# A change to a kernel

A Trainium2 kernel in raw Bass. Each change is traced through the code before it is run; then its result is given, and at the end why.

## The kernel

This version passes the check below. Parts that the changes do not touch are left out, as marked.

~~~python
from contextlib import ExitStack
from concourse import mybir
F32 = mybir.dt.float32
F32R = mybir.dt.float32r
ALU = mybir.AluOpType
ACT = mybir.ActivationFunctionType
AX_X = mybir.AxisListType.X
P = 128
D = 256
DK = D // P
S = 256
IT = S // P
# ... lines 13 to 16 left out
HALF = PAIRS // 2
BEGUN = 4
WHOLE = 3
FF_WHOLE = 2
STARTING, TURNING = 6, 4
LOADING, FF_LOADING = 12, 12
# ... lines 23 to 28 stand in the diff
NB = P // BLK
ROWS = 2 * IT
BANKS = 4
MOVES = 16 * NB
STAGES = 3
EPS = 1e-5
SCALE = DH ** -0.5
DFF = 4 * D
FT = DFF // P
WCOLS = 2048
QUARTER = WCOLS // 4
FILL, START, SECOND = ("nxt",), ("cur", "nxt"), ("prv", "cur", "nxt")
STEADY, LAST, DRAIN = ("old", "prv", "cur", "nxt"), ("old", "prv", "cur"), ("old", "prv")
LEFT, RIGHT = slice(0, DH), slice(DH, 2 * DH)
# ... lines 43 to 60 stand in the diff
    return isinstance(b, int) and b < WHOLE
def user_before(t, unit, batches):
    place = [u for u, _ in ORDER].index(unit)
    while not isinstance(t, int) or t >= -1:
        place -= 1
        if place < 0:
            place, t = place + len(ORDER), t - 1
        u, part = ORDER[place]
        if bank_of(u) != bank_of(unit):
            continue
        b = batch_of(t, part)
        if not isinstance(t, int):
            if u != ("x",):
                return u, b
        elif t >= -1 and 0 <= b < batches and (u != ("x",) or by_tensor(b)):
            return u, b
    return None
def units_of(t, n, parts):
    units = [(u, part) for u, part in STEP_UNITS[n] if part in parts and (u != ("x",) or by_tensor(t + 1))]
    early = [(("v", 0, 0), "cur")]
    if parts == FILL:
        return [user for user in units if user[0] != ("qk", 2)]
    if parts == START:
        return [(("qk", 2), "cur")] + units if n == 0 else early if n == 1 else [user for user in units if user not in early]
# ... lines 85 to 87 left out
def batch_of(t, part):
    return {"old": t - 2, "prv": t - 1, "cur": t, "nxt": t + 1}[part]
def at_least(eng, sem, value):
    if not (isinstance(value, int) and value <= 0):
        eng.wait_ge(sem, value)
def over_batches(eng, batches, iteration):
    iteration(0, START, 0)
# ... lines 95 to 101 left out
PIECES = (("qk", 0), ("qk", 2), ("qk", 4), ("v", 0), ("qk", 6), ("v", 1), ("wo", 0), ("wo", 1))
QUERIES = (0, 1, 2, 4)
OUTPUT = (6, 7)
def columns(piece):
    kind, i = piece
    if kind == "qk":
        return (0, 1), slice(i * P, (i + 2) * P)
    if kind == "v":
        return (2,), slice(i * HALF * P, (i + 1) * HALF * P)
    return (3,), None
def columns_of(w, piece, slot):
    _, cols = columns(piece)
    if cols is None:
        return w[:, slot, piece[1] * DA:(piece[1] + 1) * DA]
    return w[:, slot, :].rearrange("p (k n) -> p k n", k=DK)[:, :, cols]
def block_kernel(nc, x, ctx, ln1_g, ln1_b, ln2_g, ln2_b, ln3_g, ln3_b, sa_wq, sa_wk, sa_wv, sa_wo, sa_bo,
                 ca_wq, ca_wk, ca_wv, ca_wo, ca_bo, ff_w1, ff_b1, ff_w2, ff_b2, out):
    B = x.shape[0]
    DC = ca_wk.shape[0]
    stack = ExitStack()
    with stack:
        def sb(name, shape, dt=F32):
            return stack.enter_context(nc.sbuf_tensor(name, shape, dt))
# ... lines 125 to 128 left out
        x_sa = nc.dram_tensor("x_sa_dram", (B, S, D), F32).ap()
        x_ca = nc.dram_tensor("x_ca_dram", (B, S, D), F32).ap()
        rows_t = nc.dram_tensor("rows_t_dram", (DK, P, S), F32).ap()
        s_ps = psum("s_ps", [P, 2, 2, IT * S])
        unit_ps = psum("unit_ps", [P, BANKS, 2 * S])
# ... lines 134 to 140 left out
        ident = sb("ident", [P, P])
# ... lines 142 to 145 left out
        ctx_in = sb("ctx_in", [P, DK, S])
# ... lines 147 to 151 left out
        var_eps = sb("var_eps", [P, IT])
        rstd = sb("rstd", [P, IT])
        neg_mean = sb("neg_mean", [P, IT])
        ln_shift = sb("ln_shift", [P, IT])
        zero = sb("zero", [P, IT])
# ... lines 157 to 165 stand in the diff
        row_sum = sb("row_sum", [P, RING, 2 * IT])
        row_inv = sb("row_inv", [P, RING, 2 * IT])
        blocks = sb("blocks", [P, 2, NB, 2, IT * ROWS * BLK])
        pT = sb("pT", [P, STEPS, NB, 2, IT * ROWS * BLK])
        hid = probs[:, 0, 0:2, :]
        sb("before_attended", [P, 16])
        a_hi = sb("a_hi", [P, PAIRS, S], F32R)
        a_lo = sb("a_lo", [P, PAIRS, S], F32R)
# ... lines 174 to 176 left out
        rows_hi_at, rows_lo_at = SHIFTED_ROWS, SHIFTED_ROWS + 2 * DK * S
        hid_hi_at = rows_lo_at + 2 * DK * S + 64
        hid_lo_at = hid_hi_at + FT * S
        ff_rows_hi = transposed[:, rows_hi_at:rows_hi_at + 2 * DK * S].rearrange("p (o k s) -> p o k s", o=2, k=DK)
        ff_rows_lo = transposed[:, rows_lo_at:rows_lo_at + 2 * DK * S].rearrange("p (o k s) -> p o k s", o=2, k=DK)
        hid_hi = transposed[:, hid_hi_at:hid_hi_at + FT * S].rearrange("p (m s) -> p m s", m=FT)
        hid_lo = transposed[:, hid_lo_at:hid_lo_at + FT * S].rearrange("p (m s) -> p m s", m=FT)
        ff_w1_lo = w_lo[:].rearrange("p s n -> p (s n)")[:, SHIFTED_W1:SHIFTED_W1 + DK * WCOLS].rearrange(
            "p (k n) -> p k n", k=DK)
        ff_w2_hi = qk[:, SHIFTED_W2:SHIFTED_W2 + WCOLS]
        ff_w2_lo = qk[:, SHIFTED_W2 + WCOLS:SHIFTED_W2 + 2 * WCOLS]
        row_blocks = sb("row_blocks", [P, DK * NB, IT * BLK])
        rows_in = sb("rows_in", [P, DK, S])
# ... lines 190 to 204 left out
        class NormSemaphores:
            def __init__(self, name):
# ... lines 207 to 219 left out
                self.x_lo = sem(f"{name}_x_lo")
# ... lines 221 to 227 left out
        class Attention(NormSemaphores):
            def __init__(self, name):
# ... lines 230 to 232 left out
                self.ctx_lo = sem(f"{name}_ctx_lo")
                self.h_done = sem(f"{name}_h_done")
                self.qk_full = sem(f"{name}_qk_full")
                self.qk_hi = sem(f"{name}_qk_hi")
                self.qk_lo = sem(f"{name}_qk_lo")
                self.v_full = sem(f"{name}_v_full")
                self.v_done = sem(f"{name}_v_done")
# ... lines 240 to 250 left out
            def bank_free(self, eng, t, unit):
                user = user_before(t, unit, 2 * B)
                if user:
                    (kind, *rest), b = user
                    if kind == "qk":
                        at_least(eng, self.qk_lo, b * PAIRS + rest[0] + 1)
                    elif kind == "v":
                        at_least(eng, self.v_done, b * 4 + 2 * rest[0] + rest[1] + 1)
                    elif kind == "wo":
                        at_least(eng, self.wo_done, b * 2 + rest[0] + 1)
                    elif kind == "a":
                        at_least(eng, self.a_lo_done, b * STEPS + rest[0] + 1)
                    else:
                        at_least(eng, self.h_done, b + 1)
# ... lines 265 to 278 left out
        at = Attention("at")
        ff = FeedForwardPass("ff", 2, x_ca)
        TOTAL = 2 * B
        def pass_of(b, home):
            return home if not isinstance(b, int) else sa if b < B else ca
# ... lines 284 to 322 left out
        def piece_done(eng, ph, piece):
            i = PIECES.index(piece)
            eng.wait_ge(w_lo_done[i], (1 if ph is sa else 2) * len(columns(piece)[0]))
# ... lines 326 to 340 left out
            return "nxt" in parts and not by_tensor(t + 1)
# ... lines 342 to 347 left out
        def f32(a):
            return a.bitcast(F32)
# ... lines 350 to 354 left out
        def _(sp):
            def load_piece(i):
                for slot in columns(PIECES[i])[0]:
                    w = sa.weights[slot].rearrange("(k p) n -> p k n", p=P)
                    _, cols = columns(PIECES[i])
                    sp.dma_start(columns_of(w_stage, PIECES[i], slot), w[:, :, cols]).then_inc(piece_ld[i], 16)
# ... lines 361 to 370 left out
            def load_cross_weight(slot, quarter):
# ... lines 372 to 374 left out
                cols = slice(quarter * QUARTER, (quarter + 1) * QUARTER)
                k, part = quarter // 2, slice(quarter % 2 * QUARTER, (quarter % 2 + 1) * QUARTER)
                if w.shape[0] == DC and k:
                    sp.dma_start(w_stage[LEFT, slot, cols], w[P:, part]).then_inc(ca_ld, 16)
                    sp.dma_start(w_stage[RIGHT, slot, cols], w[P:, part]).then_inc(ca_ld, 16)
                else:
                    sp.dma_start(w_stage[:, slot, cols], w[k * P:(k + 1) * P, part]).then_inc(ca_ld, 16)
            def load_ff_weight(k, quarter):
                w, cols = ff_weights[k], slice(quarter * QUARTER, (quarter + 1) * QUARTER)
                if (k, quarter) == (0, 0):
                    wait_remainders(2)
                if len(w.shape) == 3:
                    rows = w.shape[1] // 4
                    sp.dma_start(w_stage[:, k, cols].rearrange("p (k n) -> p k n", k=rows),
                                 w[:, quarter * rows:(quarter + 1) * rows, :]).then_inc(ff_ld[k], 16)
                else:
                    sp.dma_start(w_stage[:, k, cols], w[:, cols]).then_inc(ff_ld[k], 16)
            def in_register(value):
                return value if isinstance(value, int) else sp.to_reg(value)
            def load_rows(b, rows):
# ... lines 395 to 397 left out
                sp.dma_start(x_ln[:], rows).then_inc(ff.x_ld, 16)
# ... lines 399 to 408 left out
            def load_context(ph, b):
                at_least(sp, at.ctx_lo, 2 * (b - ph.first))
                sp.dma_start(ctx_in[:], ctx[b - ph.first].rearrange("(k p) s -> p k s", p=P)).then_inc(at.ctx_ld, 16)
# ... lines 412 to 419 left out
            def store_output(b, home):
                ph = pass_of(b, home)
                sp.wait_ge(at.wo_done, 2 * b + 2)
                sp.dma_start(tiles(ph.x_to[b - ph.first]), x_out[:]).then_inc(at.stored, 16)
            def attention_iteration(t, parts, home):
# ... lines 425 to 431 left out
                for n in range(STEPS):
# ... lines 433 to 436 left out
                    if n == 3 and "cur" in parts:
                        ph = pass_of(t, home)
                        at_least(sp, at.xrb_done, t)
                        sp.dma_start(x_res[:], tiles(ph.x_in[t - ph.first])).then_inc(at.res_ld, 16)
# ... lines 441 to 454 left out
                    if n == 3 and isinstance(t, int) and t in (0, B):
                        load_output_weight(sa if t == 0 else ca, 0 if t == 0 else 1)
                    if n == 0 and isinstance(t, int) and t == 1:
# ... lines 458 to 468 left out
            for i, b in enumerate((sa_bo, ca_bo, ff_b2)):
                sp.dma_start(out_bias[:, i, :], b.unsqueeze(0).broadcast_to([P, D])).then_inc(param_ld, 16)
            over_attention(sp, attention_iteration, LOADS_FROM + LOADING, FF_LOADS_FROM + FF_LOADING)
            def iteration(t, parts, _parity):
                if by_blocks(t, parts):
                    store_row_blocks(ff, t + 1, FF_WHOLE)
                if "prv" in parts:
# ... lines 476 to 479 left out
                if "cur" in parts and parts != START:
# ... lines 481 to 488 left out
        def _(pe):
            def three(a_hi, a_lo, b_hi, b_lo):
                return [(a_hi, b_hi), (a_hi, b_lo), (a_lo, b_hi)]
            def product(dst, terms, start=True, stop=True):
                for n, (a, b) in enumerate(terms):
                    last = nc.tensor.matmul(dst, a, b, start=start and n == 0, stop=stop and n == len(terms) - 1)
                return last
            def scores(t, m):
                g = t * PAIRS + m
                r = m % RING
                pe.wait_ge(at.qk_lo, g + 1)
                at_least(pe, at.exp_done, g - 1)
                for it in range(IT):
# ... lines 502 to 509 stand in the diff
                pe.wait_ge(*landed(b, n, home))
                pe.wait_ge(at.v_done, 4 * b + (2 if n < STEPS // 2 else 4))
                for i in range(2):
                    p = pT[:, n, :, i, :].rearrange("p a (j h i c) -> p j h i a c", j=IT, h=2, i=IT)
                    for jt in range(IT):
                        for hd, part in enumerate((LEFT, RIGHT)):
                            last = nc.tensor.matmul(o[part, i * S:(i + 1) * S], v_f[:, jt, 2 * (2 * n + i) + hd, :],
                                                    p[:, jt, hd], start=jt == 0, stop=jt == IT - 1)
                last.then_inc(at.o_full, 1)
            def projection(slot, cols, side, tokens):
                terms = []
                for k in range(DK):
                    w = slice(k * DA + cols.start, k * DA + cols.stop)
                    if side == 1 and k == DK - 1:
                        terms += [(w_hi[:, slot, w], hT_hi[:, side, k, tokens]), (w_lo[:, slot, w], hT_hi[:, side, k, tokens])]
                    else:
                        terms += three(w_hi[:, slot, w], w_lo[:, slot, w], hT_hi[:, side, k, tokens], hT_lo[:, side, k, tokens])
                return terms
            def project_out(b, half, it, home):
                ph = pass_of(b, home)
                bank = unit_ps[:, bank_of(("wo", half)), :]
                if it == 0:
                    if isinstance(b, int) and b == ph.first:
                        piece_done(pe, ph, ("wo", half))
                    pe.wait_ge(at.a_lo_done, b * STEPS + 2 * half + 2)
                rows = slice(it * P, (it + 1) * P)
                last = product(bank[:, it * D:(it + 1) * D],
                               [term for m in range(half * HALF, (half + 1) * HALF)
                                for term in three(a_hi[:, m, rows], a_lo[:, m, rows], w_hi[:, 3, m * D:(m + 1) * D],
# ... lines 539 to 544 stand in the diff
                first = isinstance(b, int) and b == ph.first
# ... lines 546 to 561 stand in the diff
                        piece_done(pe, ph, ("v", c))
                    rows = slice(jt * P, (jt + 1) * P)
                    cols = slice(c * HALF * P, (c + 1) * HALF * P)
                    product(bank, [(h, w) for w, h in projection(2, cols, ph.kv, rows)]).then_inc(at.v_full, 1)
                elif unit[0] == "wo":
                    for it in range(IT):
                        project_out(b, unit[1], it, home)
                elif unit[0] == "a":
                    attend(b, unit[1], home)
                else:
                    pe.wait_ge(at.ln_done, b + 1)
                    for k in range(DK):
                        for it in range(IT):
                            last = nc.tensor.transpose(bank[:, k * S + it * P:k * S + (it + 1) * P],
                                                       x_n[:, it, k * P:(k + 1) * P], ident[:])
                    last.then_inc(at.x_full, 1)
            def hidden(t, m, parity):
                g = t * FT + m
                if m == 0:
                    pe.wait_ge(ff.x_lo, t + 1)
                at_least(pe, ff.hid_done, g - 3)
                for half in range(2):
                    cols = slice(half * DFF + m * P, half * DFF + (m + 1) * P)
                    last = product(s_ps[:, m % 4 // 2, m % 2, half * S:(half + 1) * S],
                                   [term for k in range(DK) for term in three(w_hi[:, k, cols], ff_w1_lo[:, k, cols],
                                                                              ff_rows_hi[:, parity, k, :],
                                                                              ff_rows_lo[:, parity, k, :])])
                last.then_inc(ff.p_full, 1)
            def down(b, m):
# ... lines 591 to 597 stand in the diff
                                   start=m == 0, stop=m == FT - 1)
                    if m == FT - 1:
                        last.then_inc(ff.w2_full, 1)
            def transpose_rows(b, bank):
                pe.wait_ge(ff.ln_done, b + 1)
                for k in range(DK):
                    for it in range(IT):
                        last = nc.tensor.transpose(bank[:, k * S + it * P:k * S + (it + 1) * P],
                                                   x_n[:, it, k * P:(k + 1) * P], ident[:])
                last.then_inc(ff.x_full, 1)
            def end_attention():
                last = TOTAL - 1
                pe.wait_ge(at.wo_done, 2 * last - 1)
                for it in range(IT):
                    project_out(last, 0, it, ca)
# ... lines 613 to 615 left out
                attend(last, 3, ca)
                hidden(0, BEGUN - 1, 0)
                for it in range(IT):
                    project_out(last, 1, it, ca)
            def begin_end(t):
                at.bank_free(pe, t + 1, ("wo", 1))
                for it in range(IT):
# ... lines 623 to 631 stand in the diff
            def attention_iteration(t, parts, home):
                if parts == DRAIN:
                    end_attention()
                    return
                for n in range(STEPS):
                    if "cur" in parts:
                        scores(t, 2 * n)
# ... lines 639 to 650 stand in the diff
                    if n == 2 and parts == FILL:
                        keep_busy(WARM_AGAIN)
                    if n == 3 and parts == LAST:
                        begin_end(t)
            def keep_busy(times):
                for _ in range(times):
                    nc.tensor.transpose(unit_ps[:, 3, 0:P], ident[:], ident[:])
            pe.wait_ge(const_ready, 4)
            keep_busy(WARM)
            over_attention(pe, attention_iteration)
            def iteration(t, parts, parity):
                for m in range(FT):
                    if "cur" in parts and not (parts == START and m < BEGUN):
                        hidden(t, m, parity)
                    if m == BEGUN + 1 and parts == START:
                        pe.wait_ge(at.wo_done, 2 * TOTAL)
                        transpose_rows(1, unit_ps[:, TURNED, :])
                    if m < 2 and "prv" in parts:
                        down(t - 1, m + FT - 2)
                    if m == BEGUN and parts == START:
                        pe.wait_ge(at.wo_done, 2 * TOTAL - 1)
                        pe.wait_ge(ff_w2_split, 1)
                    if "cur" in parts:
                        for d in {4: (0,), 5: (1,), 6: (2, 3), 7: (4, 5)}.get(m, ()) if parts == START else (m - 2,) if m >= 2 else ():
# ... lines 675 to 677 left out
        def _(act):
            def split_piece(p):
                i = p % len(PIECES)
                act.wait_ge(piece_ld[i], 16 * (2 if p >= len(PIECES) and i in OUTPUT else len(columns(PIECES[i])[0])))
                if p >= len(PIECES):
                    act.wait_ge(ca_ld, 16 * 16)
                    kind, j = PIECES[i]
                    if kind == "qk":
                        act.wait_ge(at.qk_full, (B - 1) * PAIRS + j + 2)
# ... lines 687 to 697 left out
            def load_rows(sems, ph, b):
# ... lines 699 to 704 left out
                rows = ph.x_in[0 if sems is ff else b - ph.first]
                whole = sems is ff or by_tensor(b)
                act.dma_start(x_ln[:], tiles(rows) if whole else rows.rearrange("(p i) d -> p i d", i=IT)).then_inc(sems.x_ld, 16)
            def normalise(sems, b):
                act.wait_ge(sems.x_ld, 16 * (b + 1))
                act.wait_ge(sems.rstd_ready, b + 1)
                whole = sems is ff or by_tensor(b)
# ... lines 712 to 716 left out
                for it in range(IT):
                    op = nc.scalar.activation(shuffled(x_n[:, it, :]) if whole else x_n[:, it, :],
                                              straight(x_ln[:, it, :]) if whole else x_ln[:, it, :], ACT.Identity,
                                              bias=ln_shift[:, it:it + 1], scale=rstd[:, it:it + 1])
                op.then_inc(sems.ln_done, 1)
            def scale_rows(b, home):
                g = pass_of(b, home).norm
                act.wait_ge(at.rows_ld, 16 * (b - WHOLE + 1))
                if isinstance(b, int) and b == ca.first:
                    act.wait_ge(rows_scaled, 2)
                act.wait_ge(at.x_lo, b)
# ... lines 728 to 732 left out
            def exponentials(t, m):
                act.wait_ge(at.max_done, t * PAIRS + m + 1)
                at_least(act, at.blocks_done, t * PAIRS + m - 1)
                for r in range(ROWS):
                    scored = s_ps[:, m % 2, r // IT, r % IT * S:(r % IT + 1) * S]
                    op = nc.scalar.activation(probs[:, m % 2, r, :].rearrange("p (j b c) -> p j b c", j=IT, c=BLK),
                                              scored.rearrange("p (j c b) -> p j b c", j=IT, c=BLK),
                                              ACT.Exp, bias=neg_max[:, m % RING, r:r + 1],
                                              accum_out=row_sum[:, m % RING, r:r + 1])
                op.then_inc(at.exp_done, 1)
            def attended_hi(b, n):
# ... lines 744 to 746 left out
                nc.scalar.copy(a_hi[:, 2 * n:2 * n + 2, :],
                               attended_bank(b, n).rearrange("p (i s) -> p i s", i=2)).then_inc(at.a_hi_done, 1)
            def split_rows(b, free):
                if free:
                    at_least(act, at.qk_full, b * PAIRS)
                else:
                    at_least(act, at.v_full, 4 * b)
                act.wait_ge(at.h_done, b + 1)
                nc.scalar.copy(hT_hi[:, 0, :, :], hT[:]).then_inc(at.x_hi, 1)
            def split_context(b):
                at_least(act, at.v_full, 4 * b)
                act.wait_ge(at.ctx_ld, 16 * (b - ca.first + 1))
                at_least(act, at.ctx_lo, 2 * (b - ca.first))
                nc.scalar.copy(hT_hi[:, 1, :, :], ctx_in[:]).then_inc(at.ctx_hi, 1)
            def split_unit(t, unit, part):
                b = batch_of(t, part)
# ... lines 763 to 769 stand in the diff
                    act.wait_ge(at.v_full, 4 * b + 2 * c + jt + 1)
                    at_least(act, at.o_full, b * STEPS - 2 + 2 * c)
                    nc.scalar.copy(v_f[:, jt, c * PAIRS:(c + 1) * PAIRS, :],
                                   bank.rearrange("p (h d) -> p h d", d=DH)).then_inc(at.v_done, 1)
            def gelu(t, m):
# ... lines 775 to 777 left out
                nc.scalar.activation(gate[:, m % 2, :], s_ps[:, m % 4 // 2, m % 2, S:2 * S], ACT.Gelu,
                                     bias=b1_col[:, FT + m:FT + m + 1]).then_inc(ff.gate_done, 1)
            def hidden_hi(t, m):
                act.wait_ge(ff.hid_done, t * FT + m + 1)
                nc.scalar.copy(hid_hi[:, m, :], hid[:, m % 2, :]).then_inc(ff.u_hi, 1)
            def rows_hi(b, side):
                act.wait_ge(ff.h_done, b + 1)
                nc.scalar.copy(ff_rows_hi[:, side, :, :], hT[:]).then_inc(ff.x_hi, 1)
            def end_attention():
                last = TOTAL - 1
                rows_hi(0, 0)
                attended_hi(last, 1)
                attended_hi(last, 2)
# ... lines 791 to 795 left out
                attended_hi(last, 3)
            def attention_iteration(t, parts, home):
# ... lines 798 to 803 left out
                in_context = parts != FILL and pass_of(t, home).has_ctx
                to_context = "nxt" in parts and pass_of(t + 1, home).has_ctx
                def apply_norms(n):
                    for sems, _, b, _, m in norms(t, parts, home):
                        if n == m:
                            if sems is ff:
                                act.wait_ge(at.row_blocks, TOTAL - WHOLE)
# ... lines 811 to 817 stand in the diff
                        split_rows(t + 1, False)
                    for p in hi_first(t, n):
                        split_piece(p)
                    if n == 3 and parts == LAST:
                        act.wait_ge(at.qk_full, TOTAL * PAIRS)
                        split_ff_weight(0)
                    if "cur" in parts:
                        exponentials(t, 2 * n)
                    if n == 1 and "prv" in parts:
                        attended_hi(t - 1, 0)
                    for user in early:
                        split_unit(t, *user)
                    if "cur" in parts:
                        exponentials(t, 2 * n + 1)
# ... lines 832 to 843 stand in the diff
                        if user[0] == ("qk", 7) and in_context and "nxt" in parts:
                            split_rows(t + 1, True)
                    if parts not in (SECOND, STEADY):
                        apply_norms(n)
                    if n == 2 and parts == SECOND:
# ... lines 849 to 862 left out
            def iteration(t, parts, parity):
                for m in range(FT):
                    if "cur" in parts and not (parts == START and m < 2):
# ... lines 866 to 870 left out
                    if "nxt" in parts and m == (FT - 2 if parts == START else FT - 3):
# ... lines 872 to 874 left out
        def _(dve):
            def split_queries(p):
                dve.wait_ge(w_hi_done, p + 1)
                nc.vector.scalar_tensor_tensor(columns_of(w_lo, PIECES[p], 0), columns_of(w_stage, PIECES[p], 0), SCALE,
                                               f32(columns_of(w_hi, PIECES[p], 0)), ALU.mult,
                                               ALU.subtract).then_inc(w_lo_done[p], 1)
            def split_ff_weight(k):
                dve.wait_ge(ff_hi_done, k + 1)
                nc.vector.tensor_tensor(ff_w1_lo[:, k, :], w_stage[:, k, :], f32(w_hi[:, k, :]), ALU.subtract).then_inc(ff_lo_done, 1)
            def norm_statistics(ph, b):
                dve.wait_ge(ph.x_ld, 16 * (b + 1))
                for it in range(IT):
                    op = nc.vector.bn_stats(bn[:, it, :], x_ln[:, it, :])
                op.then_inc(ph.bn_done, 1)
            def norm_moments(ph):
                for it in range(IT):
                    op = nc.vector.bn_aggr(mean_var[:, it, :], bn[:, it, :])
                op.then_inc(ph.stats_done, 1)
            def normalise(ph, b):
                whole = isinstance(b, int) and b < FF_WHOLE
                dve.wait_ge(ph.stats_done, b + 1)
                dve.wait_ge(ph.rstd_ready, b + 1)
                for it in range(IT):
                    op = nc.vector.tensor_scalar(shuffled(x_n[:, it, :]) if whole else x_n[:, it, :],
                                                 straight(x_ln[:, it, :]) if whole else x_ln[:, it, :],
                                                 mean_var[:, it, 0:1], rstd[:, it:it + 1], ALU.subtract, ALU.mult)
# ... lines 901 to 908 left out
            def maxima(t, m):
                dve.wait_ge(at.s_full, t * PAIRS + m + 1)
                nc.vector.tensor_reduce(neg_max[:, m % RING, :], s_ps[:, m % 2, :, :].rearrange("p h (i j) -> p (h i) j", j=S),
                                        AX_X, ALU.max, negate=True).then_inc(at.max_done, 1)
            def invert_sums(t, m):
                dve.wait_ge(at.exp_done, t * PAIRS + m + 1)
                nc.vector.reciprocal(row_inv[:, m % RING, :], row_sum[:, m % RING, :]).then_inc(at.inv_done, 1)
            def transpose_blocks(t, m, home):
# ... lines 917 to 919 left out
                if m % 2 == 0 and not (isinstance(b, int) and b < 0):
                    dve.wait_ge(*landed(b, k, home))
                nc.vector.transpose(blocks[:, n % 2, :, m % 2, :].rearrange("p b (j r c) -> p r j b c", j=IT, c=BLK),
                                    probs[:, m % 2, :, :].rearrange("p r (j b c) -> p r j b c", j=IT, c=BLK)
                                    ).then_inc(at.blocks_done, 1)
            def attended_lo(b, n):
                dve.wait_ge(at.a_hi_done, b * STEPS + n + 1)
                nc.vector.tensor_tensor(a_lo[:, 2 * n:2 * n + 2, :], attended_bank(b, n).rearrange("p (i s) -> p i s", i=2),
# ... lines 928 to 936 stand in the diff
                for k in range(DK):
                    op = scale_shift(pass_of(b, home), k, unit_ps[:, bank_of(("x",)), k * S:(k + 1) * S])
                op.then_inc(at.h_done, 1)
            def x_remainder(b):
                dve.wait_ge(at.x_hi, b + 1)
                nc.vector.tensor_tensor(hT_lo[:, 0, :, :], hT[:], f32(hT_hi[:, 0, :, :]), ALU.subtract).then_inc(at.x_lo, 1)
            def context_remainder(b):
                dve.wait_ge(at.ctx_hi, b - ca.first + 1)
                nc.vector.tensor_tensor(hT_lo[:, 1, 0, :], ctx_in[:, 0, :], f32(hT_hi[:, 1, 0, :]), ALU.subtract).then_inc(at.ctx_lo, 1)
            def project_out(b, half):
                dve.wait_ge(at.wo_full, 2 * b + half + 1)
                if half == 0:
                    dve.wait_ge(at.xrb_done, b + 1)
                    at_least(dve, at.stored, 16 * b)
                else:
                    dve.wait_ge(at.wo_done, 2 * b + 1)
                other = x_out if half else x_rb
                nc.vector.tensor_tensor(x_out[:], unit_ps[:, bank_of(("wo", half)), :].rearrange("p (i d) -> p i d", d=D),
                                        other[:], ALU.add).then_inc(at.wo_done, 1)
            def gated(t, m):
# ... lines 957 to 959 left out
                nc.vector.scalar_tensor_tensor(hid[:, m % 2, :], s_ps[:, m % 4 // 2, m % 2, 0:S], b1_col[:, m:m + 1],
# ... lines 961 to 968 left out
            def rows_lo(b, side):
                dve.wait_ge(ff.x_hi, b + 1)
                nc.vector.tensor_tensor(ff_rows_lo[:, side, :, :], hT[:], f32(ff_rows_hi[:, side, :, :]), ALU.subtract).then_inc(ff.x_lo, 1)
            def scale_transposed(b, bank):
                dve.wait_ge(ff.x_full, b + 1)
                for k in range(DK):
                    op = scale_shift(ff, k, bank[:, k * S:(k + 1) * S])
# ... lines 976 to 980 left out
            def end_attention():
                last = TOTAL - 1
                scale_transposed(0, s_ps[:, 1, 1, :])
                transpose_blocks(last, PAIRS - 1, ca)
                attended_lo(last, 0)
                attended_lo(last, 1)
                rows_lo(0, 0)
                attended_lo(last, 2)
                project_out(last, 0)
# ... lines 990 to 994 left out
                attended_lo(last, 3)
# ... lines 996 to 999 left out
                project_out(last, 1)
            def attention_iteration(t, parts, home):
# ... lines 1002 to 1004 left out
                in_context = parts != FILL and pass_of(t, home).has_ctx
                to_context = "nxt" in parts and pass_of(t + 1, home).has_ctx
                for n in range(STEPS):
                    pairs = [(batch_of(t, part), unit[1]) for unit, part in units_of(t, n, parts) if unit[0] == "qk"]
                    if n == 3 and "nxt" in parts and not in_context:
# ... lines 1010 to 1015 stand in the diff
                        transpose_blocks(t, 2 * n - 1, home)
                    elif n == 0 and "prv" in parts:
                        transpose_blocks(t - 1, PAIRS - 1, home)
                    if "cur" in parts:
                        maxima(t, 2 * n + 1)
# ... lines 1021 to 1028 stand in the diff
                        split_ff_weight(0)
                    if n == 2 and "prv" in parts:
                        attended_lo(t - 1, 3)
                    for pair in pairs[:{0: 2 if parts == START else 1, 1: 0, 2: 1, 3: 2}[n]]:
                        qk_remainders(*pair)
# ... lines 1034 to 1039 left out
                    if n == 1 and "prv" in parts:
# ... lines 1041 to 1044 left out
                    if n != 1 and "cur" in parts:
                        transpose_blocks(t, 2 * n, home)
                    if "cur" in parts:
                        invert_sums(t, 2 * n + 1)
                    if n == 1 and "prv" in parts:
                        attended_lo(t - 1, 1)
                        attended_lo(t - 1, 2)
                    if n == 1 and "cur" in parts:
                        transpose_blocks(t, 2 * n, home)
                    for pair in pairs[{0: 2 if parts == START else 1, 1: 0, 2: 1, 3: 3}[n]:]:
                        qk_remainders(*pair)
                    if n == 0 and "old" in parts:
# ... lines 1057 to 1062 stand in the diff
                        scale_inputs(t + 1, home)
                    if n == 2 and blocks_ahead(t, parts):
# ... lines 1065 to 1072 stand in the diff
                    if n == 3 and parts == LAST:
                        project_out(t - 1, 1)
            over_attention(dve, attention_iteration)
            def iteration(t, parts, parity):
                for m in range(FT):
                    if m == FT - 2 and rows_ahead(t, parts):
                        dve.wait_ge(ff.bn_done, t + 3)
                    if (m == FT - 2 and by_blocks(t, parts)) or (m == FT - 1 and parts == START):
                        rows_lo(t + 1, 1 - parity)
                    if "cur" in parts and not (parts == START and m < BEGUN):
                        gated(t, m)
                    if m == 0 and by_blocks(t, parts):
                        dve.wait_ge(ff.x_full, 2)
                        normalise(ff, t + 1)
# ... lines 1087 to 1093 stand in the diff
                        scale_transposed(1, unit_ps[:, TURNED, :])
                    if m == FT - 4 and by_blocks(t, parts):
                        scale_rows(t + 1)
                    if m == FT - 3 and rows_ahead(t, parts):
                        norm_statistics(ff, t + 2)
                    if m == FT - 2 and rows_ahead(t, parts):
                        norm_moments(ff)
                if parts == START:
# ... lines 1102 to 1104 left out
        def _(pool):
# ... lines 1106 to 1108 left out
            nc.gpsimd.memset(ident[:], 0.0).then_inc(ident_zero, 1)
            pool.wait_ge(ident_zero, 1)
            nc.gpsimd.affine_select(out=ident[:], in_=ident[:], compare_op=ALU.not_equal, fill=1.0, base=0,
                                    pattern=[[-1, P]], channel_multiplier=1).then_inc(const_ready, 1)
            pool.wait_ge(const_ready, 4)
            def deviation(ph, b):
                pool.wait_ge(ph.stats_done, b + 1)
                nc.gpsimd.tensor_tensor(var_eps[:], mean_var[:, :, 1], eps[:], ALU.add).then_inc(ph.eps_done, 1)
                nc.gpsimd.tensor_tensor(neg_mean[:], zero[:], mean_var[:, :, 0], ALU.subtract).then_inc(ph.eps_done, 1)
# ... lines 1118 to 1127 left out
            def split_piece(p):
                i = p % len(PIECES)
                pool.wait_ge(w_hi_done, p + 1)
                for slot in columns(PIECES[i])[0]:
                    if p >= len(PIECES) or slot > 0:
                        nc.gpsimd.tensor_tensor(columns_of(w_lo, PIECES[i], slot), columns_of(w_stage, PIECES[i], slot % STAGES),
                                                f32(columns_of(w_hi, PIECES[i], slot)), ALU.subtract).then_inc(w_lo_done[i], 1)
            def normalise(t, m):
                pool.wait_ge(at.inv_done, t * PAIRS + m + 1)
                nc.gpsimd.tensor_tensor(probs[:, m % 2, :, :], probs[:, m % 2, :, :],
                                        row_inv[:, m % RING, :].unsqueeze(2).broadcast_to([P, ROWS, S]),
                                        ALU.mult).then_inc(at.norm_done, 1)
            def context_remainders(b):
# ... lines 1141 to 1143 left out
                nc.gpsimd.tensor_tensor(hT_hi[RIGHT, 1, 1, :], ctx_in[RIGHT, 1, :], f32(hT_hi[RIGHT, 1, 1, :]),
                                        ALU.subtract).then_inc(at.ctx_lo, 1)
                pool.wait_ge(at.ctx_lo, 2 * c + 2)
            def hidden_lo(t, m):
                pool.wait_ge(ff.u_hi, t * FT + m + 1)
                nc.gpsimd.tensor_tensor(hid_lo[:, m, :], hid[:, m % 2, :], f32(hid_hi[:, m, :]), ALU.subtract).then_inc(ff.u_lo, 1)
            def end_attention():
                pool.wait_ge(ff_hi_done, 2)
                nc.gpsimd.tensor_tensor(ff_w1_lo[:, 1, :], w_stage[:, 1, :], f32(w_hi[:, 1, :]), ALU.subtract).then_inc(ff_lo_done, 1)
                residual(at, TOTAL - 1, ca.norm)
                pool.wait_ge(ff_hi_done, 3)
                nc.gpsimd.tensor_tensor(ff_w2_lo, w_stage[:, 2, :], f32(ff_w2_hi), ALU.subtract).then_inc(ff_w2_split, 1)
# ... lines 1156 to 1215 left out
~~~

## The check

Each version is built for the chip and then run in the instruction-level simulator with its race detector on. The run must end, and the outputs must be finite and agree with the reference within bounds. A version can fail by a data race, a semaphore race, a deadlock, NaN or inf, wrong values, a read of memory that it has not written, or a refusal by the build. The simulator fills memory that was never written with NaN and refuses most reads of bytes that still belong to an earlier tile.

## Change 1, to the kernel above

~~~diff
--- before.py
+++ after.py
@@ -23,6 +23,7 @@
 LOADS_FROM, FF_LOADS_FROM = 3, 3
 WARM, WARM_AGAIN = 28, 14
 STEPS = PAIRS // 2
+K_BEHIND_Q, QK_APART, QK_RING = 368, 640, 2688
 SHIFTED_W1, SHIFTED_W2, SHIFTED_ROWS = 32, 80, 16
 RING = 4
 BLK = 32
@@ -43,18 +44,18 @@
 STEP_UNITS = (
     ((("qk", 3), "cur"), (("qk", 4), "cur"), (("qk", 5), "cur"), (("wo", 1), "old")),
     ((("a", 0), "prv"), (("a", 1), "prv"), (("a", 2), "prv"), (("a", 3), "prv")),
-    ((("v", 0, 0), "cur"), (("qk", 6), "cur"), (("qk", 7), "cur"), (("v", 0, 1), "cur"), (("v", 1, 0), "cur"),
+    ((("qk", 6), "cur"), (("qk", 7), "cur"), (("v", 0, 0), "cur"), (("v", 0, 1), "cur"), (("v", 1, 0), "cur"),
      (("v", 1, 1), "cur"), (("x",), "nxt")),
-    ((("wo", 0), "prv"), (("qk", 0), "nxt"), (("qk", 1), "nxt"), (("qk", 2), "nxt")),
+    ((("qk", 0), "nxt"), (("qk", 1), "nxt"), (("qk", 2), "nxt"), (("wo", 0), "prv")),
 )
 ORDER = [user for step in STEP_UNITS for user in step]
-BANK_OF = {("qk", 3): 0, ("qk", 4): 3, ("qk", 5): 1, ("wo", 1): 2,
-           ("a", 0): 0, ("a", 1): 3, ("a", 2): 1, ("a", 3): 2,
-           ("v", 0, 0): 0, ("qk", 6): 3, ("qk", 7): 1, ("v", 0, 1): 0, ("v", 1, 0): 2, ("v", 1, 1): 3, ("x",): 0,
-           ("wo", 0): 1, ("qk", 0): 0, ("qk", 1): 3, ("qk", 2): 2}
+BANK_OF = {("qk", 3): 3, ("qk", 4): 2, ("qk", 5): 1, ("wo", 1): 0,
+           ("a", 0): 3, ("a", 1): 0, ("a", 2): 1, ("a", 3): 2,
+           ("qk", 6): 0, ("qk", 7): 3, ("v", 0, 0): 1, ("v", 0, 1): 2, ("v", 1, 0): 0, ("v", 1, 1): 1, ("x",): 3,
+           ("qk", 0): 3, ("qk", 1): 2, ("qk", 2): 0, ("wo", 0): 1}
 assert set(BANK_OF) == {u for u, _ in ORDER} and len(STEP_UNITS) == STEPS
-LAST_ATTENDED = (0, 3, 2, 3)
-TURNED = 2
+LAST_ATTENDED = (3, 2, 0, 3)
+TURNED, DOWN = 2, (1, 3)
 def bank_of(unit):
     return BANK_OF[unit]
 def by_tensor(b):
@@ -157,9 +158,9 @@
         hT = sb("hT", [P, DK, S])
         hT_hi = sb("hT_hi", [P, 2, DK, S], F32R)
         hT_lo = sb("hT_lo", [P, 2, DK, S], F32R)
-        qk = sb("qk", [P, 4 * RING * S + SHIFTED_W2 + 48], F32R)
-        qk_hi = qk[:, 0:2 * RING * S].rearrange("p (r a s) -> p r a s", r=RING, a=2)
-        qk_lo = qk[:, 2 * RING * S:4 * RING * S].rearrange("p (r a s) -> p r a s", r=RING, a=2)
+        qk = sb("qk", [P, 2 * QK_RING], F32R)
+        qk_hi, qk_lo = ([qk[:, o + r * QK_APART:o + r * QK_APART + 2 * K_BEHIND_Q].rearrange("p (a s) -> p a s", a=2)[:, :, 0:S]
+                         for r in range(RING)] for o in (0, QK_RING))
         v_f = sb("v_f", [P, IT, H, DH])
         probs = sb("probs", [P, 2, ROWS, S])
         neg_max = sb("neg_max", [P, RING, 2 * IT])
@@ -502,8 +503,8 @@
                     rows = slice(it * P, (it + 1) * P)
                     for n, (q, k) in enumerate(((qk_hi, qk_hi), (qk_hi, qk_lo), (qk_lo, qk_hi))):
                         for hd, part in enumerate((LEFT, RIGHT)):
-                            last = nc.tensor.matmul(s_ps[:, m % 2, hd, it * S:(it + 1) * S], q[part, r, 0, rows],
-                                                    k[part, r, 1, :], start=n == 0, stop=n == 2)
+                            last = nc.tensor.matmul(s_ps[:, m % 2, hd, it * S:(it + 1) * S], q[r][part, 0, rows],
+                                                    k[r][part, 1, :], start=n == 0, stop=n == 2)
                 last.then_inc(at.s_full, 1)
             def attend(b, n, home):
                 o = attended_bank(b, n)
@@ -539,6 +540,19 @@
                                                   w_lo[:, 3, m * D:(m + 1) * D])])
                 if it == IT - 1:
                     last.then_inc(at.wo_full, 1)
+            def queries(b, m, home):
+                ph = pass_of(b, home)
+                if m == 0:
+                    pe.wait_ge(at.x_lo, b + 1)
+                if isinstance(b, int) and b == ph.first and m % 2 == 0:
+                    piece_done(pe, ph, ("qk", m))
+                product(unit_ps[:, bank_of(("qk", m)), 0:S], projection(0, slice(m * P, (m + 1) * P), 0, slice(0, S)))
+            def keys(b, m, home):
+                ph = pass_of(b, home)
+                if m == 0 and ph.has_ctx:
+                    pe.wait_ge(at.ctx_lo, 2 * (b - ph.first + 1))
+                product(unit_ps[:, bank_of(("qk", m)), S:2 * S],
+                        projection(1, slice(m * P, (m + 1) * P), ph.kv, slice(0, S))).then_inc(at.qk_full, 1)
             def run_unit(t, home, unit, part):
                 b = batch_of(t, part)
                 ph = pass_of(b, home)
@@ -546,16 +560,8 @@
                 bank = unit_ps[:, bank_of(unit), :]
                 at.bank_free(pe, t if (unit, part) in ORDER else t - 1, unit)
                 if unit[0] == "qk":
-                    m = unit[1]
-                    if m == 0:
-                        pe.wait_ge(at.x_lo, b + 1)
-                    if first and m % 2 == 0:
-                        piece_done(pe, ph, ("qk", m))
-                    cols = slice(m * P, (m + 1) * P)
-                    product(bank[:, 0:S], projection(0, cols, 0, slice(0, S)))
-                    if m == 0 and ph.has_ctx:
-                        pe.wait_ge(at.ctx_lo, 2 * (b - ph.first + 1))
-                    product(bank[:, S:2 * S], projection(1, cols, ph.kv, slice(0, S))).then_inc(at.qk_full, 1)
+                    queries(b, unit[1], home)
+                    keys(b, unit[1], home)
                 elif unit[0] == "v":
                     _, c, jt = unit
                     if first and jt == 0:
@@ -591,7 +597,7 @@
                 pe.wait_ge(ff.u_lo, b * FT + m + 1)
                 if m == 0:
                     at_least(pe, ff.y_done, IT * b)
-                for it, bank in enumerate((unit_ps[:, 0, :], unit_ps[:, 1, :])):
+                for it, bank in enumerate(unit_ps[:, i, :] for i in DOWN):
                     rows = slice(it * P, (it + 1) * P)
                     last = product(bank[:, 0:D], three(hid_hi[:, m, rows], hid_lo[:, m, rows],
                                                        ff_w2_hi[:, m * D:(m + 1) * D], ff_w2_lo[:, m * D:(m + 1) * D]),
@@ -623,9 +629,8 @@
                     project_out(t - 1, 1, it, ca)
                 pe.wait_ge(at.exp_done, TOTAL * PAIRS)
                 transpose_rows(0, s_ps[:, 1, 1, :])
-                pe.wait_ge(at.v_done, 4 * t + 2)
+                pe.wait_ge(at.v_done, 4 * t + 4)
                 attend(t, 0, ca)
-                pe.wait_ge(at.v_done, 4 * t + 4)
                 attend(t, 1, ca)
                 pe.wait_ge(at.wo_done, 2 * t)
                 attend(t, 2, ca)
@@ -639,12 +644,15 @@
                         scores(t, 2 * n + 1)
                     units = units_of(t, n, parts)
                     if n == 3 and "prv" in parts and "nxt" in parts:
-                        at.bank_free(pe, t, ("wo", 0))
-                        project_out(t - 1, 0, 0, home)
-                        run_unit(t, home, ("qk", 0), "nxt")
-                        run_unit(t, home, ("qk", 1), "nxt")
-                        run_unit(t, home, ("qk", 2), "nxt")
-                        project_out(t - 1, 0, 1, home)
+                        if by_tensor(t + 1):
+                            run_unit(t, home, ("wo", 0), "prv")
+                        for m in range(3):
+                            at.bank_free(pe, t, ("qk", m))
+                            queries(t + 1, m, home)
+                        for m in range(3):
+                            keys(t + 1, m, home)
+                        if not by_tensor(t + 1):
+                            run_unit(t, home, ("wo", 0), "prv")
                     else:
                         for unit, part in units:
                             run_unit(t, home, unit, part)
@@ -763,7 +771,7 @@
                 bank = unit_ps[:, bank_of(unit), :]
                 if unit[0] == "qk":
                     act.wait_ge(at.qk_full, b * PAIRS + unit[1] + 1)
-                    nc.scalar.copy(qk_hi[:, unit[1] % RING, :, :],
+                    nc.scalar.copy(qk_hi[unit[1] % RING],
                                    bank.rearrange("p (a s) -> p a s", a=2)).then_inc(at.qk_hi, 1)
                 elif unit[0] == "v":
                     _, c, jt = unit
@@ -811,7 +819,10 @@
                             normalise(sems, b)
                 for n in range(STEPS):
                     evacuated = [user for user in units_of(t, n, parts) if user[0][0] in ("qk", "v")]
-                    early = evacuated[:{0: 2 if parts == START else 1, 1: 1, 2: 1 if parts == START else 2, 3: 2}[n]]
+                    early = evacuated[:{0: 2 if parts == START else 1, 1: 1, 2: 1, 3: 2}[n]]
+                    late = evacuated[len(early):]
+                    if late and late[0][0] == ("qk", 7) and late[1][0] == ("v", 0, 0):
+                        late[:2] = late[1::-1]
                     if n == 2 and parts == STEADY:
                         apply_norms(1)
                     if n == 3 and parts == FILL:
@@ -832,12 +843,11 @@
                     if n == 1 and "prv" in parts:
                         for k in range(1, STEPS):
                             attended_hi(t - 1, k)
-                    for user in evacuated[len(early):]:
-                        if user[0] == ("v", 1, 1) and "nxt" in parts:
-                            if not in_context:
-                                split_rows(t + 1, False)
-                            if to_context:
-                                split_context(t + 1)
+                    for user in late:
+                        if user[0] == ("v", 1, 1) and "nxt" in parts and not in_context:
+                            split_rows(t + 1, False)
+                        if user[0] == ("v", 1, 0 if in_context else 1) and to_context:
+                            split_context(t + 1)
                         split_unit(t, *user)
                         if user[0] == ("qk", 5) and blocks_next(t, parts):
                             scale_rows(t + 1, home)
@@ -928,9 +938,9 @@
                                         f32(a_hi[:, 2 * n:2 * n + 2, :]), ALU.subtract).then_inc(at.a_lo_done, 1)
             def qk_remainders(b, m):
                 dve.wait_ge(at.qk_hi, b * PAIRS + m + 1)
-                nc.vector.tensor_tensor(qk_lo[:, m % RING, :, :],
+                nc.vector.tensor_tensor(qk_lo[m % RING],
                                         unit_ps[:, bank_of(("qk", m)), :].rearrange("p (a s) -> p a s", a=2),
-                                        f32(qk_hi[:, m % RING, :, :]), ALU.subtract).then_inc(at.qk_lo, 1)
+                                        f32(qk_hi[m % RING]), ALU.subtract).then_inc(at.qk_lo, 1)
             def scale_inputs(b, home):
                 dve.wait_ge(at.x_full, b + 1)
                 at_least(dve, at.x_lo, b)
@@ -1010,6 +1020,8 @@
                         x_remainder(t + 1)
                     if "cur" in parts:
                         maxima(t, 2 * n)
+                    if n == 0 and "prv" in parts:
+                        qk_remainders(t, 2)
                     if n == 3 and to_context:
                         context_remainder(t + 1)
                     if n and "cur" in parts:
@@ -1021,8 +1033,6 @@
                     if parts != FILL:
                         for p in lo_vector(t, n):
                             split_queries(p)
-                    if n == 0 and "prv" in parts:
-                        qk_remainders(t, 2)
                     if "cur" in parts:
                         invert_sums(t, 2 * n)
                     if n == 3 and parts == LAST:
@@ -1057,6 +1067,8 @@
                         project_out(t - 2, 1)
                     if n == 3 and "prv" in parts:
                         project_out(t - 1, 0)
+                    if n == 2 and "nxt" in parts and in_context:
+                        x_remainder(t + 1)
                     if n == 2 and "nxt" in parts and by_tensor(t + 1):
                         if parts == FILL:
                             dve.wait_ge(norm_ld, 16 * 2)
@@ -1065,8 +1077,6 @@
                         transpose_rows(at, t + 2)
                     if n == 2 and isinstance(t, int) and t == 2:
                         scale_context_norm()
-                    if n == 2 and "nxt" in parts and in_context:
-                        x_remainder(t + 1)
                     if parts == FILL:
                         for p in lo_vector(t, n):
                             split_queries(p)
@@ -1087,7 +1097,7 @@
                         transpose_rows(ff, t + 1)
                     if m == 1 and "prv" in parts:
                         dve.wait_ge(ff.xrb_done, t)
-                        for it, bank in enumerate((unit_ps[:, 0, :], unit_ps[:, 1, :])):
+                        for it, bank in enumerate(unit_ps[:, b, :] for b in DOWN):
                             dve.wait_ge(ff.w2_full, IT * (t - 1) + it + 1)
                             nc.vector.tensor_tensor(x_out[:, it, :], bank[:, 0:D], x_rb[:, it, :], ALU.add).then_inc(ff.y_done, 1)
                     if m == BEGUN + 1 and parts == START:
~~~

### Trace

1. Hunks in order.
- Constants `K_BEHIND_Q, QK_APART, QK_RING = 368, 640, 2688`.
- `STEP_UNITS`: step 2 becomes qk6, qk7, v00, v01, v10, v11, x; step 3 becomes qk0, qk1, qk2, wo0.
- `BANK_OF`, `LAST_ATTENDED = (3, 2, 0, 3)` and `DOWN = (1, 3)` redraw the four `unit_ps` banks.
- `qk` is 5376 columns; `qk_hi` and `qk_lo` become lists of four views. The operands in `scores`, `split_unit` and `qk_remainders` follow.
- PE: `queries` and `keys` are split out of `run_unit`; in step 3 all queries run, then all keys, with wo0 before or after. `down` takes its banks from `DOWN`. `begin_end` waits for `v_done` 4t+4 before the first attend.
- ACT: a shorter early list in step 2, qk7 and v00 swapped, `split_context` earlier in context.
- DVE: `qk_remainders(t, 2)` moves ahead, `x_remainder` moves before `scale_inputs`, and the final add reads `DOWN`.

2. Layout of `qk`. Ring view r covers r*640 to r*640+736, but only columns 0..255 and 368..623 of it are kept, and the next view begins at 640. For r=3 the slice ends at 1920+736 = 2656, under 2688. Low views start at 2688 and end at 5344, under 5376. `ff_w2_lo` ends at 80+4096 = 4176, inside the tensor. Growth is 5376-4224 = 1152 words, 4608 bytes; the full SBUF total cannot be formed from the printed lines. Both operands keep legal two-level free patterns with unit inner step.

3. Do steady banks hand over correctly? `bank_free` derives the previous user from `ORDER`. Walking one middle trip gives bank 3: qk3, a0, qk7, (x), qk0. Bank 2: qk4, a3, v01, qk1. Bank 1: qk5, a2, v00, v11, wo0. Bank 0: wo1, a1, qk6, v10, qk2. Each hand-over waits on `qk_lo`, `v_done`, `wo_done`, `a_lo_done` or `h_done`, so these are closed by `at.bank_free(pe, ...)`.

4. Does the query/key split break accumulation? Query products finish in columns 0:S of a bank before keys start in S:2S. The second `start` clears bits, not data, as the Trainium skill's PSUM page states, and no query group is open by then. `qk_full` is still incremented by keys 0, 1, 2 in order. The `ctx_lo` wait remains ahead of key 0, and `x_lo` ahead of query 0.

5. Can ACT's swap hang? After early qk6 it takes v00, then qk7. PE issues qk7 into bank 3 after a0, then v00 into bank 1 after a2; neither needs ACT's qk7 copy. In context `split_context(t + 1)` waits for `v_full` 4(t+1) before v10 is evacuated. PE's v11 uses bank 1 and needs only v00's `v_done`; v10 needs `qk_lo` for qk6, which DVE produces from `pairs[:1]`. No cycle appears.

6. `x_remainder` before `scale_inputs`: on one batch it would wait for an `x_hi` that depends on the later `h_done`. That needs `in_context` with `by_tensor(t + 1)`, hence t >= B and t+1 < 3. B is not printed, though the separate loop at `LOADS_FROM` and the t==2 context-norm preparation suggest a larger B. For later batches ACT's `scale_rows` supplies `h_done` in step 0. The early `qk_remainders(t, 2)` needs only `qk_hi` from the previous step 3, and `qk_lo` order stays 2, 3, 4.

7. End of attention. `attend(t,0)` in bank 3 follows qk7, whose `qk_lo` was awaited by `scores`. `attend(t,1)` in bank 2 follows v01, covered by `v_done` 4t+4. `attend(t,2)` in bank 0 follows wo1, covered by `wo_done` 2t. The last attend reuses bank 3 from attend 0; `project_out(last, 0)` waits for `a_lo_done` 4*last+2. `project_out(last, 1)` in bank 0 waits for all four. `DOWN` banks 1 and 3 are distinct from `TURNED` 2, and the wait for `wo_done` 2*TOTAL-1 precedes `down`.

8. Which accesses name a bank by number instead of through `BANK_OF`? `keep_busy` does: `nc.tensor.transpose(unit_ps[:, 3, 0:P], ident[:], ident[:])`, untouched. Its first call, `keep_busy(WARM)`, precedes every unit. The second is at `if n == 2 and parts == FILL: keep_busy(WARM_AGAIN)`, 14 transposes.

9. What is live there? In FILL t = -1, part nxt means batch 0. `units_of(-1, 2, FILL)` keeps `(("x",), "nxt")`, since `by_tensor(0)` is true. `"prv"` is absent from FILL, so the else branch runs `run_unit`. It transposes `x_n` into `bank[:, k * S + it * P:...]`; the bank was 0 and is now 3. The last transpose increments `x_full`. Columns 0:P hold k=0, it=0.

10. Does a wait separate them? After `last.then_inc(at.x_full, 1)` PE goes straight to `keep_busy`, whose body contains no wait. DVE's `scale_inputs(0, home)` waits for `x_full` 1 and reads `unit_ps[:, bank_of(("x",)), k * S:(k + 1) * S]`, columns 0:256 of bank 3 first. Its later `h_done` is awaited by PE only at qk0 in step 3, after the warm-up writes. So PE writes bank 3 columns 0:128 while DVE's read is unordered with them. The skill's PSUM page makes TensorE write against VectorE read in one bank and quadrant a collision as well. Formerly x sat in bank 0, so bank 3 was idle scratch here.

11. Weighing. The unordered write is met in the very first fill trip, on every schedule, ahead of any later batch. It would also place identity data in `hT`, but the missing order is the first fault, since the detector watches exactly this pair. SBUF space and the B-dependent hang in step 6 are weaker possibilities. Forecast: a data race on `unit_ps` bank 3 between `keep_busy(WARM_AGAIN)` and `scale_inputs(0)`.

Verdict before the run: it fails with a data race (chance of passing: 4 in 100).

### Result

The version failed with a data race.

~~~text
PsumBankConflict: PSUM bank conflict (core 0): DVE READ(unit_ps) and the earlier PE WRITE(unit_ps) both use PSUM bank 7, partitions 0-31, and nothing orders them: the earlier instruction is PE instruction #46 and engine DVE is only synchronized with PE instructions through #32.
Prior Instruction I-1716 :  PE Matmult out=[dt.float32@unit_ps_set+1536:[[2048, 128], [1, 128]]] in=[dt.float32@ident_set:[[128, 128], [1, 128]], dt.float32@ident_set:[[128, 128], [1, 128]]] start_tensor_calc=True stop_tensor_calc=True is_transpose=True tile_size=(128, 128) tile_position=(0, 0) 
Current Instruction I-11800 : DVE TensorScalarPtr wait:S[at_x_full]>=1 out=[dt.float32@hT_set:[[512, 128], [1, 256]]] in=[dt.float32@unit_ps_set+1536:[[2048, 128], [1, 256]], dt.float32@ln_gain_set:[[6, 128], [1, 1]], dt.float32@ln_bias_set:[[6, 128], [1, 1]]] op0=AluOpType.mult reverse0=False op1=AluOpType.add reverse1=False apply_transpose=False is_tensor_scalar_addr=False is_scalar_tensor_tensor=False is_tensor_tensor_scan=False negate_second_output=False 
~~~

## Trying a fix

Step 10 found it: the earlier PE write at `unit_ps_set+1536` is `keep_busy(WARM_AGAIN)` in bank 3 of `unit_ps`, and the DVE read is `scale_inputs(0, home)` waiting for `at_x_full` 1. `BANK_OF[("x",)]` became 3; the scratch transposes need a bank without a reader.

~~~diff
--- before.py
+++ after.py
@@ -663,5 +663,5 @@
             def keep_busy(times):
                 for _ in range(times):
-                    nc.tensor.transpose(unit_ps[:, 3, 0:P], ident[:], ident[:])
+                    nc.tensor.transpose(unit_ps[:, 1, 0:P], ident[:], ident[:])
             pe.wait_ge(const_ready, 4)
             keep_busy(WARM)
~~~

Up to the second burst, FILL has put only x into a bank, and it then adds qk0 and qk1, in banks 3 and 2. Bank 1 has no reader until qk5 of the START trip overwrites it, behind the burst in PE order and with its own start flag. No count or space changes. The remaining risk is a fault hidden behind this early one, such as the moved `x_remainder` in the context pass; the printed hand-overs look closed. Chance of passing: 85 in 100.

The patched version passed the check.

The run confirms that moving the scratch transposes to bank 1 closes the conflict, and it shows no second fault behind it; the patched version was not run on a chip. The patch cures the fault: the warm-up no longer touches the bank that x waits in. It adds no wait and gives up no part of the change. The printed code shows no other `unit_ps` bank named by a literal number.

## Why change 1 failed

A bank may serve as scratch where no accumulation group is open in it, the scratch writes destroy nothing still to be read, and they are ordered against every other engine's use, and any other row tile's, of the same bank and partitions. Before the change x had bank 0, which left bank 3 free at that point. On a chip the result could be wrong (not run): by the Trainium skill's PSUM page, a TensorE write and a VectorE read that meet in one bank and quadrant raise `PSUM_COLLISION`, and the read mostly returns wrong data. The rule comes from the message and that page.

The trace in hindsight. The forecast before the first run was right, and steps 8 to 10 decided it. Step 6 rested on an unprinted B and on `scale_rows`, whose `h_done` increment is left out; step 7 rested on left-out `attended_bank` and `end_attention` lines. The patched version has the same `qk` layout, `x_remainder` order and end banks, so the doubts about space, a hang and those banks did not show in the check. Step 11's identity data in `hT` depends on timing, and no run shows it.

To carry over. When a change redraws a table of PSUM banks, search for accesses that name a bank by literal number, such as warm-up transposes, and check at each call what in that bank is still unread, and whether the other engines' uses of it are ordered against the call.
